# Start-up work of the first trips moved between VectorE, ScalarE and GpSimd: table copy, second rotation of trip 0, first decay scans, residual order

A Trainium2 kernel in raw Bass, reviewed for correctness before it was run.

## The reference

~~~python
import numpy as np
import jax
import jax.numpy as jnp
def _softmax(x, axis=-1):
    return jax.nn.softmax(x, axis=axis)
def _gelu(x):
    return jax.nn.gelu(x, approximate=True)
def _silu(x):
    return jax.nn.silu(x)
def _sigmoid(x):
    return jax.nn.sigmoid(x)
def _layernorm(x, axis=-1, eps=1e-05):
    m = jnp.mean(x, axis=axis, keepdims=True)
    v = jnp.var(x, axis=axis, keepdims=True)
    return (x - m) / jnp.sqrt(v + eps)
def _scatter_add(tgt, idx, src, axis=0):
    return tgt.at[idx].add(src)
def _segment_sum(src, seg, n):
    return jax.ops.segment_sum(src, seg, n)
kernel_name = 'mk_decoder_postln_d1_seqx_r2_dc2866'
def setup_inputs(seed: int=0):
    np.random.seed(seed)
    _w = jnp.asarray
    def _rec_inputs():
        import jax
        import jax.numpy as jnp
        _rk = jax.random.key(seed)
        x = -0.000125 + 0.9999 * jax.random.normal(jax.random.fold_in(_rk, 1), (16, 256, 512), jnp.float32)
        _lenS = 256 - jax.random.randint(jax.random.fold_in(_rk, 7), (16,), 0, max(1, 256 // 4) + 1, jnp.int32)
        _lenS2 = 256 - jax.random.randint(jax.random.fold_in(_rk, 8), (16,), 0, max(1, 256 // 4) + 1, jnp.int32)
        _ctx_1024P = jax.random.normal(jax.random.fold_in(_rk, 11), (16, 16, 512), jnp.float32)
        _ctx_1024c = jax.random.dirichlet(jax.random.fold_in(_rk, 511), 0.3 * jnp.ones((16,), jnp.float32), (16, 256))
        _ctx_1024t = jnp.einsum('bsk,bkd->bsd', _ctx_1024c, _ctx_1024P)
        _ctx_1024t = _ctx_1024t * jax.lax.rsqrt(jnp.mean(jnp.square(_ctx_1024t)) + 1e-12) * 0.953939
        ctx_1024 = -1.52775e-05 + 0.999936 * (_ctx_1024t + 0.3 * jax.random.normal(jax.random.fold_in(_rk, 611), (16, 256, 512), jnp.float32))
        return (x, ctx_1024)
    x, ctx_1024 = _rec_inputs()
    def _L0_attn_setup():
        import jax, jax.numpy as jnp
        import numpy as np
        import math
        B, L, HID, NH = (4, 2048, 512, 8)
        DH = HID // NH
        THETA = 10000.0
        def _rope_tables(seq_len, dh):
            half = dh // 2
            inv_freq = 1.0 / THETA ** (jnp.arange(half, dtype=jnp.float32) / half)
            freqs = jnp.arange(seq_len, dtype=jnp.float32)[:, None] * inv_freq[None, :]
            return (jnp.cos(freqs), jnp.sin(freqs))
        def _apply_rope(x, cos, sin):
            half = x.shape[-1] // 2
            x1, x2 = (x[..., :half], x[..., half:2 * half])
            c = cos[None, None]
            s = sin[None, None]
            return jnp.concatenate([x1 * c - x2 * s, x1 * s + x2 * c], axis=-1)
        key = jax.random.key(seed)
        ks = jax.random.split(key, 9)
        def xav(k, sh):
            lim = math.sqrt(6.0 / (sh[0] + sh[1]))
            return jax.random.uniform(k, sh, jnp.float32, -lim, lim)
        return {'x': jax.random.normal(ks[0], (B, L, HID), jnp.float32), 'norm_w': jnp.ones((HID,), jnp.float32), 'Wq': xav(ks[1], (HID, HID)), 'Wk': xav(ks[2], (HID, HID)), 'Wv': xav(ks[3], (HID, HID)), 'Wbeta': xav(ks[4], (NH, HID)), 'bbeta': jnp.full((NH,), 2.0, jnp.float32), 'Wig': xav(ks[5], (NH, HID)), 'big': jnp.zeros((NH,), jnp.float32), 'Wog': xav(ks[6], (NH, HID)), 'bog': jnp.zeros((NH,), jnp.float32), 'Wout': xav(ks[7], (HID, HID)), 'bout': jnp.zeros((HID,), jnp.float32)}
    _L0_attn_all = _L0_attn_setup()
    _L0_attn_in = {k: v for k, v in _L0_attn_all.items() if k in ('norm_w', 'Wq', 'Wk', 'Wv', 'Wbeta', 'bbeta', 'Wig', 'big', 'Wog', 'bog', 'Wout', 'bout')}
    del _L0_attn_all
    def _L0_xattn_setup():
        import jax, jax.numpy as jnp
        import numpy as np
        DECAY = 0.9
        key = jax.random.key(seed)
        k1, k2, k3 = jax.random.split(key, 3)
        B, S, D = (8, 2048, 512)
        q = jax.random.normal(k1, (B, S, D), dtype=jnp.float32)
        k = jax.random.normal(k2, (B, S, D), dtype=jnp.float32)
        v = jax.random.normal(k3, (B, S, D), dtype=jnp.float32)
        return {'q': q, 'k': k, 'v': v}
    _L0_xattn_all = _L0_xattn_setup()
    _L0_xattn_in = {k: v for k, v in _L0_xattn_all.items() if k in ()}
    del _L0_xattn_all
    def _L0_ffn_setup():
        import jax, jax.numpy as jnp
        import numpy as np
        MICRO_BATCHES = 4
        NUM_EXPERTS = 8
        EPS = 1e-05
        key = jax.random.key(seed)
        ks = jax.random.split(key, 8)
        B, S, D = (8, 1024, 512)
        E, F = (NUM_EXPERTS, 4 * D)
        x = jax.random.normal(ks[0], (B, S, D), dtype=jnp.float32)
        gamma = jnp.ones((D,), jnp.float32)
        beta = jnp.zeros((D,), jnp.float32)
        gate_w = jax.random.normal(ks[1], (E, D), jnp.float32) * (1.0 / np.sqrt(D))
        w1 = jax.random.normal(ks[2], (E, D, F), jnp.float32) * (1.0 / np.sqrt(D))
        b1 = jnp.zeros((E, F), jnp.float32)
        w2 = jax.random.normal(ks[3], (E, F, D), jnp.float32) * (1.0 / np.sqrt(F))
        b2 = jnp.zeros((E, D), jnp.float32)
        return {'x': x, 'gamma': gamma, 'beta': beta, 'gate_w': gate_w, 'w1': w1, 'b1': b1, 'w2': w2, 'b2': b2}
    _L0_ffn_all = _L0_ffn_setup()
    _L0_ffn_in = {k: v for k, v in _L0_ffn_all.items() if k in ('gamma', 'beta', 'gate_w', 'w1', 'b1', 'w2', 'b2')}
    del _L0_ffn_all
    return {'x': x, 'ctx_1024': ctx_1024, 'L0_attn_norm_w': _L0_attn_in['norm_w'], 'L0_attn_Wq': _L0_attn_in['Wq'], 'L0_attn_Wk': _L0_attn_in['Wk'], 'L0_attn_Wv': _L0_attn_in['Wv'], 'L0_attn_Wbeta': _L0_attn_in['Wbeta'], 'L0_attn_bbeta': _L0_attn_in['bbeta'], 'L0_attn_Wig': _L0_attn_in['Wig'], 'L0_attn_big': _L0_attn_in['big'], 'L0_attn_Wog': _L0_attn_in['Wog'], 'L0_attn_bog': _L0_attn_in['bog'], 'L0_attn_Wout': _L0_attn_in['Wout'], 'L0_attn_bout': _L0_attn_in['bout'], 'L0_ffn_gamma': _L0_ffn_in['gamma'], 'L0_ffn_beta': _L0_ffn_in['beta'], 'L0_ffn_gate_w': _L0_ffn_in['gate_w'], 'L0_ffn_w1': _L0_ffn_in['w1'], 'L0_ffn_b1': _L0_ffn_in['b1'], 'L0_ffn_w2': _L0_ffn_in['w2'], 'L0_ffn_b2': _L0_ffn_in['b2']}
def reference(x, ctx_1024, L0_attn_norm_w, L0_attn_Wq, L0_attn_Wk, L0_attn_Wv, L0_attn_Wbeta, L0_attn_bbeta, L0_attn_Wig, L0_attn_big, L0_attn_Wog, L0_attn_bog, L0_attn_Wout, L0_attn_bout, L0_ffn_gamma, L0_ffn_beta, L0_ffn_gate_w, L0_ffn_w1, L0_ffn_b1, L0_ffn_w2, L0_ffn_b2):
    import jax
    import jax.numpy as jnp
    def _L0_attn_ref(x, norm_w, Wq, Wk, Wv, Wbeta, bbeta, Wig, big, Wog, bog, Wout, bout):
        import jax, jax.numpy as jnp
        import numpy as np
        import math
        B, L, HID, NH = (4, 2048, 512, 8)
        DH = HID // NH
        THETA = 10000.0
        def _rope_tables(seq_len, dh):
            half = dh // 2
            inv_freq = 1.0 / THETA ** (jnp.arange(half, dtype=jnp.float32) / half)
            freqs = jnp.arange(seq_len, dtype=jnp.float32)[:, None] * inv_freq[None, :]
            return (jnp.cos(freqs), jnp.sin(freqs))
        def _apply_rope(x, cos, sin):
            half = x.shape[-1] // 2
            x1, x2 = (x[..., :half], x[..., half:2 * half])
            c = cos[None, None]
            s = sin[None, None]
            return jnp.concatenate([x1 * c - x2 * s, x1 * s + x2 * c], axis=-1)
        Bq, Lq, _ = x.shape
        h = x * jax.lax.rsqrt(jnp.mean(x * x, axis=-1, keepdims=True) + 1e-06) * norm_w
        def heads(W):
            return jnp.einsum('bld,ed->ble', h, W).reshape(Bq, Lq, NH, DH).transpose(0, 2, 1, 3)
        q, k, v = (heads(Wq), heads(Wk), heads(Wv))
        cos, sin = _rope_tables(Lq, DH)
        q = _apply_rope(q, cos, sin)
        k = _apply_rope(k, cos, sin)
        def gate(W, b):
            return jax.nn.sigmoid(jnp.einsum('bld,hd->blh', h, W) + b).transpose(0, 2, 1)
        beta, ig, og = (gate(Wbeta, bbeta), gate(Wig, big), gate(Wog, bog))
        scale = 1.0 / math.sqrt(DH)
        qT = q.transpose(2, 0, 1, 3)
        kT = k.transpose(2, 0, 1, 3)
        vT = v.transpose(2, 0, 1, 3)
        fT = beta.transpose(2, 0, 1)
        gT = ig.transpose(2, 0, 1)
        oT = og.transpose(2, 0, 1)
        M0 = jnp.zeros((Bq, NH, DH, DH), x.dtype)
        def step(M, inp):
            q_t, k_t, v_t, f_t, g_t, o_t = inp
            M = M * f_t[..., None, None] + g_t[..., None, None] * scale * (k_t[..., :, None] * v_t[..., None, :])
            y_t = jnp.einsum('bhd,bhde->bhe', q_t, M) * o_t[..., None]
            return (M, y_t)
        _, yT = jax.lax.scan(step, M0, (qT, kT, vT, fT, gT, oT))
        y = yT.transpose(1, 0, 2, 3).reshape(Bq, Lq, HID)
        return jnp.einsum('bld,ed->ble', y, Wout) + bout
    def _L0_xattn_ref(q, k, v):
        import jax, jax.numpy as jnp
        import numpy as np
        DECAY = 0.9
        kv = jnp.swapaxes(k * v, 0, 1)
        def step(r, kv_t):
            r = DECAY * r + kv_t
            return (r, r)
        r0 = jnp.zeros(q.shape[:1] + q.shape[2:], dtype=q.dtype)
        _, rs = jax.lax.scan(step, r0, kv)
        return q * jnp.swapaxes(rs, 0, 1)
    def _L0_ffn_ref(x, gamma, beta, gate_w, w1, b1, w2, b2):
        import jax, jax.numpy as jnp
        import numpy as np
        MICRO_BATCHES = 4
        NUM_EXPERTS = 8
        EPS = 1e-05
        B, S, D = x.shape
        E = w1.shape[0]
        xf = x.reshape(MICRO_BATCHES, -1, D)
        T = xf.shape[1]
        mu = jnp.mean(xf, axis=-1, keepdims=True)
        var = jnp.mean(jnp.square(xf - mu), axis=-1, keepdims=True)
        xn = (xf - mu) * jax.lax.rsqrt(var + EPS) * gamma + beta
        _logits = jnp.einsum('mtd,ed->mte', xn, gate_w)
        _ = jax.lax.top_k(_logits, 2)
        tpe = T // E
        xe = xn.reshape(MICRO_BATCHES, E, tpe, D)
        h = jax.nn.gelu(jnp.einsum('metd,edf->metf', xe, w1) + b1[None, :, None, :], approximate=False)
        y = jnp.einsum('metf,efd->metd', h, w2) + b2[None, :, None, :]
        out = xf + y.reshape(MICRO_BATCHES, T, D)
        return out.reshape(B, S, D)
    x = _layernorm(x + _L0_attn_ref(x, L0_attn_norm_w, L0_attn_Wq, L0_attn_Wk, L0_attn_Wv, L0_attn_Wbeta, L0_attn_bbeta, L0_attn_Wig, L0_attn_big, L0_attn_Wog, L0_attn_bog, L0_attn_Wout, L0_attn_bout), axis=-1)
    x = _layernorm(x + _L0_xattn_ref(x, ctx_1024, ctx_1024), axis=-1)
    x = _layernorm(x + _L0_ffn_ref(x, L0_ffn_gamma, L0_ffn_beta, L0_ffn_gate_w, L0_ffn_w1, L0_ffn_b1, L0_ffn_w2, L0_ffn_b2), axis=-1)
    return x
_drawn_inputs = setup_inputs
def setup_inputs(seed=0):
    import zlib
    import numpy as np
    out = dict(_drawn_inputs(seed))
    spreads = {'L0_attn_norm_w': (1.0, 0.2),
     'L0_attn_bbeta': (2.0, 0.2),
     'L0_attn_big': (0.0, 0.507),
     'L0_attn_bog': (0.0, 0.563),
     'L0_attn_bout': (0.0, 0.1),
     'L0_ffn_gamma': (1.0, 0.2),
     'L0_ffn_beta': (0.0, 0.1),
     'L0_ffn_b1': (0.0, 0.1),
     'L0_ffn_b2': (0.0, 0.1)}
    factors = {}
    for name, (base, spread) in spreads.items():
        noise = np.random.default_rng([zlib.crc32(name.encode()), seed]).standard_normal(out[name].shape)
        drawn = base * np.exp(spread * noise) if base else spread * noise
        out[name] = jnp.asarray(drawn.astype(out[name].dtype))
    for name, factor in factors.items():
        out[name] = (out[name] * factor).astype(out[name].dtype)
    return out
~~~

## The kernel before

This version passed the check below.

Parts that the change does not touch are left out, as marked.

~~~python
import math
from contextlib import ExitStack
import numpy as np
import concourse.bass as bass
from concourse import mybir
F32 = mybir.dt.float32
F32R = mybir.dt.float32r
ALU = mybir.AluOpType
ACT = mybir.ActivationFunctionType
P = 128
B, L, D = 16, 256, 512
NH, DH = 8, 64
HALF = DH // 2
NT = L // P
KC = D // P
WARM_UP = 13
E, F = 8, 2048
NM = 4
FC = F // P
SC = 4
CS = FC // SC
SLAB = F // SC
NG = 3 * NH
SCANS = {3: (0, 1), 5: (2, 3, 4), 7: (5, 6, 7)}
LOW_ROW = 32
DW = P + L
RMS_EPS, LN_EPS = 1e-6, 1e-5
DECAY, THETA = 0.9, 10000.0
SBUF_FROM = 16512
# ... lines 30 to 59 left out
def layer_program(nc, scope, x, xT, ctx_in, norm_w, wT, wgT, bg, woutT, bout, gamma, beta, w1, b1, w2, b2,
                  rope, decay, out):
    f_dram = nc.dram_tensor("f_dram", [2, NH * L], F32, kind="Internal").ap()
    rms_dram = nc.dram_tensor("rms_dram", [2, L], F32, kind="Internal").ap()
    x2_dram = nc.dram_tensor("x2_dram", [B * NT, P, D], F32, kind="Internal").ap()
    x2_view = x2_dram.rearrange("(m t) p d -> t p m d", t=E)
    out_view = out.rearrange("b (j p) d -> (b j) p d", p=P).rearrange("(m t) p d -> t p m d", t=E)
    T = NM * P
# ... lines 68 to 74 left out
    def bank(name, cols=512):
        return scope.enter_context(nc.psum_tensor(name, [P, cols], F32))
    def sem(name):
        return scope.enter_context(nc.semaphore(name))
# ... lines 79 to 172 left out
    CONSTS = 3
    W_GATES = KC
    W_OF = {2: W_GATES + KC, 0: W_GATES + 2 * KC, 1: W_GATES + 3 * KC}
    W_OUT = W_GATES + 4 * KC
# ... lines 177 to 256 left out
    with nc.Block() as block:
        @block.sync
        def _(sp):
# ... lines 260 to 281 left out
            def spread_f(b):
                sp.wait_ge(gates_done, b.after(1, 1))
                sp.dma_start(f_dram[b.odd].rearrange("(h t) -> h t", h=NH), gates[0:NH, :]).then_inc(f_stored, 16)
                sp.wait_ge(f_stored, b.after(16, 16))
                if b.n == 1:
                    sp.wait_ge(decay_done, NH)
                rows = f_dram[b.odd].rearrange("(h t) -> h t", h=NH)
                sp.dma_start(f_all[:, :, P:DW], rows.partition_broadcast(P)).then_inc(f_in, 16)
# ... lines 290 to 294 left out
            load_w(1)
            sp.dma_start(memory_raw[:], decay).then_inc(tables_in, 16)
            load_xT(Step(1))
            load_x(Step(1))
            sp.dma_start(bout_all[:, 0, :], bout.partition_broadcast(P)).then_inc(tables_in, 16)
            sp.dma_start(wout_raw[:], woutT.rearrange("(k p) n -> p k n", p=P)).then_inc(w_in[3], 16)
            spread_f(Step(0))
# ... lines 302 to 366 left out
            load_w1(ahead, 0)
            sp.wait_ge(decay_done, last.after(NH, NH))
            load_w2(ahead, 0)
            sp.wait_ge(qk_turned, last.after(2 * NT, 2 * NT))
# ... lines 371 to 386 left out
        def _(act):
# ... lines 388 to 397 left out
            def x_high(b):
                act.wait_ge(xT_in, b.after(16, 16))
                if b.n >= 2:
                    act.wait_ge(qk_mm, (b - 2).after(NT, NT))
                act.activation(xT_hi[b.odd], xT_raw[:], ACT.Copy).then_inc(xT_hi_done, 1)
            def scale_rope(b):
                act.wait_ge(rms_done, b.after(1, 1))
                if b.n >= 1:
                    act.wait_ge(rope_done, (b - 1).after(NT, NT))
                else:
                    act.wait_ge(rope_in, 16)
                for j in range(NT):
                    act.activation(rope_x[:, j, :], rope_sb[:, j, :], ACT.Copy,
                                   scale=rms[:, b.odd, j:j + 1]).then_inc(rope_scaled, 1)
            act.wait_ge(ident_zero, 9)
# ... lines 413 to 415 left out
            for k in range(KC):
                act.activation(wg_hi[:, k, :], wg_raw[:, k, :], ACT.Copy, scale=normw[:, k:k + 1]).then_inc(w_hi, 1)
            def weights_high(n):
                act.wait_ge(w_in[n], 16)
                for k in range(KC):
                    if n < 3:
                        act.activation(wqkv_hi[:, k, n * D:(n + 1) * D], w_raw[n][:, k, :], ACT.Copy,
                                       scale=normw[:, k:k + 1]).then_inc(w_hi, 1)
                    else:
                        act.activation(wout_hi[:, k, :], wout_raw[:, k, :], ACT.Copy).then_inc(w_hi, 1)
            def y_high(b, c):
                act.wait_ge(y_mm, b.after(KC, c + 1))
                if b.n >= 1 and c == 0:
                    act.wait_ge(out_mm, (b - 1).after(NT, NT))
                act.activation(yT_hi[:, c, :], value_bank(b, c)[:, 0:L], ACT.Copy).then_inc(y_hi_done, 1)
            def gate_low(b):
                act.wait_ge(gates_ps, b.after(1, 1))
                if b.n >= 1:
                    act.wait_ge(gates_done, (b - 1).after(1, 1))
                act.activation(gates_sum[:], gate_ps[LOW_ROW:LOW_ROW + NG, 0:L], ACT.Copy).then_inc(gates_low_out, 1)
            def gate(b):
                act.wait_ge(gates_summed, b.after(1, 1))
                if b.n >= 1:
                    act.wait_ge(f_stored, (b - 1).after(16, 16))
                    if b.n >= 2:
                        act.wait_ge(decay_done, (b - 1).after(NH, NH))
                    act.wait_ge(gates_turned, (b - 1).after(1, 1))
                act.activation(gates[:], gates_sum[:], ACT.Sigmoid, bias=gate_bias[:]).then_inc(gates_done, 1)
            def keep_qkT(b, j):
                if b.n >= 1 and j == 0:
                    act.wait_ge(s_mm, (b - 1).after(NH, NH))
                for n, dst in enumerate((qT, kT)):
                    act.wait_ge(qk_turned, b.after(2 * NT, 2 * j + n + 1))
                    act.activation(dst[:, :, j * P:(j + 1) * P], turn[n][:].rearrange("p (k t) -> p k t", k=KC),
                                   ACT.Copy).then_inc(qkT_done, 1)
            def square_ctx(b):
                act.wait_ge(ctx_loaded[b.odd], b.pair(16, 16))
                if b.n == 0:
                    act.wait_ge(tables_in, 16 * 2)
                for j in range(NT):
                    c = c_sb[b.odd][:, j, :]
                    act.activation(c, c, ACT.Square, scale=shrink[:, j:j + 1]).then_inc(ctx_squared, 1)
                act.wait_ge(ctx_squared, b.after(NT, NT))
                if b.n == 0:
                    act.wait_ge(w_lo, W_OUT)
                act.activation(ctx_hi, c_sb[b.odd][:], ACT.Copy).then_inc(ctx_hi_done, 1)
            def grow_memory(b):
                for j in range(NT):
                    act.wait_ge(mem_mm, b.after(NT, j + 1))
                    if j == 0:
                        act.wait_ge(ctx_lo_done, b.after(1, 1))
                    act.activation(c_sb[b.odd][:, j, :], memory(b)[j], ACT.Identity, bias=one[:],
                                   scale=grow[:, j:j + 1]).then_inc(mem_grown, 1)
            def scale_x2(b):
                act.wait_ge(shift_done, b.after(1, 1))
                for j in range(NT):
                    act.activation(res[:, j, :], res[:, j, :], ACT.Identity, bias=shift[:, j:j + 1],
                                   scale=rstd[:, j:j + 1]).then_inc(x2_done, 1)
            def body(b):
                if (b - 1).within(B) and b.n <= B - 1:
                    keep_qkT(b - 1, 1)
                if (b + 1).within(B) and b.n >= 0:
                    if b.n >= 1:
                        x_high(b + 1)
                    square_x(b + 1)
                if b.n == 0:
                    weights_high(3)
                if 2 <= b.n <= B - 1:
                    square_ctx(b - 1)
                for c in range(KC):
                    if (b - 1).within(B):
                        y_high(b - 1, c)
                    if 1 <= b.n <= B - 1 and c == 0:
                        scale_rope(b)
                    if b.n == 1 and c == 0:
                        square_ctx(b - 1)
                    if (b - 2).within(B) and b.n <= B and c == 0:
                        scale_x2(b - 2)
                    if b.n == B - 1 and c == 2:
                        expert_normalize(Step(0), 0)
                    if b.n == B and c in (1, 3):
                        gelu(Step(0), c // 2)
                if b.n == -1:
                    weights_high(2)
                    square_x(b + 1)
                    weights_high(0)
                    weights_high(1)
                    scale_rope(b + 1)
                if b.within(B):
                    keep_qkT(b, 0)
                if (b + 1).within(B):
                    gate_low(b + 1)
                if b.n == -1:
                    x_high(b + 2)
                if (b + 1).within(B):
# ... lines 511 to 523 left out
            def split_w1(e, s):
# ... lines 525 to 528 left out
                else:
                    act.wait_ge(up_mm, e.after(FC, CS * (s - 1)))
                act.activation(w1_hi[s % 2][:], w1_raw[s % 2][:], ACT.Copy).then_inc(w1_hi_done, 1)
            def split_w2(e, s):
                e, s = slab(e, s)
# ... lines 534 to 537 left out
                else:
                    act.wait_ge(down_mm, e.after(FC, CS * (s - 1)))
                act.activation(w2_hi[s % 2][:], w2_raw[s % 2][:], ACT.Copy).then_inc(w2_hi_done, 1)
            def token_high(e, k):
                act.wait_ge(xn_turned, e.after(KC, k + 1))
                act.activation(turn[k % 2][:], turn[k % 2][:], ACT.Identity, bias=beta_sb[:, k:k + 1],
                               scale=gamma_sb[:, k:k + 1]).then_inc(xnT_done, 1)
                act.wait_ge(xnT_done, e.after(KC, k + 1))
                act.activation(xnT_hi[e.odd][:, k, :], turn[k % 2][:], ACT.Copy).then_inc(xnT_hi_done, 1)
            def expert_normalize(e, n):
                src, dst = ((x2, xn), (e_res, e_res))[n]
# ... lines 549 to 579 left out
        def _(pool):
# ... lines 581 to 597 left out
            def rms_scale(b):
# ... lines 599 to 602 left out
                scale = rms[:, b.odd, :]
                pool.tensor_tensor(scale, sumsq[:], rms_eps[:], ALU.add).then_inc(rms_pre, 1)
                pool.wait_ge(rms_pre, b.after(1, 1))
                pool.tensor_tensor(scale, scale, minus_half[:], ALU.pow).then_inc(rms_done, 1)
# ... lines 607 to 614 left out
            def norm_scale(b):
                pool.wait_ge(mean_done[1], b.after(NT, NT))
                if b.n >= 1:
                    pool.wait_ge(x2_done, (b - 1).after(NT, NT))
                pool.tensor_tensor(shift[:], mean_var[0][:, :, 1], ln_eps[:], ALU.add).then_inc(eps_scaled, 1)
                pool.wait_ge(eps_scaled, b.after(2, 1))
                pool.tensor_tensor(shift[:], shift[:], ln_eps[:], ALU.mult).then_inc(eps_scaled, 1)
                pool.wait_ge(eps_scaled, b.after(2, 2))
                pool.tensor_tensor(rstd[:], mean_var[1][:, :, 1], shift[:], ALU.add).then_inc(var_eps, 1)
                pool.wait_ge(var_eps, b.after(1, 1))
                pool.tensor_tensor(rstd[:], rstd[:], minus_half[:], ALU.pow).then_inc(rstd_done, 1)
                pool.tensor_tensor(shift[:], mean_var[1][:, :, 0], minus_one[:, 0:NT], ALU.mult).then_inc(minus_mean, 1)
                pool.wait_ge(rstd_done, b.after(1, 1))
                pool.wait_ge(minus_mean, b.after(1, 1))
                pool.tensor_tensor(shift[:], shift[:], rstd[:], ALU.mult).then_inc(shift_done, 1)
            def context_low(b):
                pool.wait_ge(ctx_hi_done, b.after(1, 1))
# ... lines 632 to 634 left out
            def rotate(b, j):
                pool.wait_ge(rope_done, b.after(NT, j + 1))
                a = rot_a[j]
                if b.n == 0:
                    pool.wait_ge(gates_tok, NT + 1)
                pool.tensor_tensor(a, a, rot_b[j], ALU.add).then_inc(rot_done, 1)
                pool.wait_ge(rot_done, b.after(NT, j + 1))
                q = rot_a[j][:, 0:D].rearrange("p (h d) -> p h d", h=NH)
                o = o_tok[:, b.odd, j, :].unsqueeze(2).broadcast_to([P, NH, DH])
                pool.tensor_tensor(q, q, o, ALU.mult).then_inc(qo_done, 1)
            def residual(b):
                pool.wait_ge(x_in[b.odd], b.pair(16, 16))
                if b.n == 0:
                    pool.wait_ge(tables_in, 16 * 2)
                if b.n >= 2:
                    pool.wait_ge(res_done, (b - 2).after(NT, NT))
                pool.tensor_tensor(xb[b.odd][:], x_sb[b.odd][:], bout_all[:].broadcast_to([P, NT, D]), ALU.add).then_inc(xb_done, 1)
            def body(b):
                if b.n == -1:
                    x_low(b + 1)
                if b.n == 0:
                    x_low(b + 1)
                    rotate(b, 0)
                if (b + 1).within(B):
                    rms_scale(b + 1)
                    if b.n >= 1:
                        x_low(b + 1)
                if (b - 2).within(B):
                    norm_scale(b - 2)
                if b.n == B:
                    split_w2(Step(0), 0)
                if (b - 1).within(B):
                    context_low(b - 1)
                if b.n == 1:
                    residual(b)
                if b.within(B) and b.n >= 1:
                    rotate(b, 0)
                if b.n == B - 1:
                    expert_scale(Step(0), 0)
                if b.n == 0:
                    residual(b)
                if b.within(B):
                    rotate(b, 1)
                if (b + 1).within(B) and b.n >= 1:
                    residual(b + 1)
                if b.n == B - 1:
                    first_w1_low()
            def expert_scale(e, n):
                pool.wait_ge(e_mean_done[n], e.after(NM, NM))
                pool.tensor_tensor(e_rstd[n][:], e_mean_var[n][:, :, 1], e_ln_eps[:], ALU.add).then_inc(e_var_eps[n], 1)
                pool.tensor_tensor(e_shift[n][:], e_mean_var[n][:, :, 0], minus_one[:], ALU.mult).then_inc(e_minus_mean[n], 1)
                pool.wait_ge(e_var_eps[n], e.after(1, 1))
                pool.tensor_tensor(e_rstd[n][:], e_rstd[n][:], e_minus_half[:], ALU.pow).then_inc(e_rstd_done[n], 1)
                pool.wait_ge(e_minus_mean[n], e.after(1, 1))
                pool.wait_ge(e_rstd_done[n], e.after(1, 1))
                pool.tensor_tensor(e_shift[n][:], e_shift[n][:], e_rstd[n][:], ALU.mult).then_inc(e_shift_done[n], 1)
            def add_b2(e):
                pool.wait_ge(x2_in, e.after(16, 16))
                pool.wait_ge(b2_in, e.after(16, 16))
                pool.wait_ge(xn_done, e.after(NM, NM))
                if e.n >= 1:
                    pool.wait_ge(e_res_done, e.after(NM, 0))
                else:
                    pool.wait_ge(u_done, NT * B)
                pool.tensor_tensor(x2b[:], x2[:], b2_all[:].broadcast_to([P, NM, D]), ALU.add).then_inc(x2b_half, 1)
                pool.wait_ge(x2b_half, e.after(1, 1))
                pool.tensor_tensor(x2b[:], x2b[:], x2[:], ALU.add).then_inc(x2b_done, 1)
            def first_w1_low():
                pool.wait_ge(w1_hi_done, 1)
# ... lines 704 to 730 left out
            for m in range(NM):
                pool.wait_ge(e_mean_done[1], last.after(NM, m + 1))
                scale = e_rstd[1][:, m:m + 1]
                pool.tensor_tensor(scale, e_mean_var[1][:, m, 1:2], e_ln_eps[:, m:m + 1], ALU.add).then_inc(e_var_eps[1], 1)
                pool.wait_ge(e_var_eps[1], last.after(1, m + 1))
                pool.tensor_tensor(scale, scale, e_minus_half[:, m:m + 1], ALU.pow).then_inc(e_rstd_done[1], 1)
        @block.vector
        def _(dve):
            dve.wait_ge(const_in, 16 * CONSTS)
            for k in range(KC):
                dve.wait_ge(w_hi, k + 1)
                dve.scalar_tensor_tensor(out=wg_lo[:, k, :], in0=wg_raw[:, k, :], scalar=normw[:, k:k + 1],
                                         in1=wg_hi[:, k, :].bitcast(F32), op0=ALU.mult, op1=ALU.subtract).then_inc(w_lo, 1)
            def weights_low(n, ks=range(KC)):
                for k in ks:
                    dve.wait_ge(w_hi, KC + (1, 2, 0, 3)[n] * KC + k + 1)
                    if n < 3:
                        cols = slice(n * D, (n + 1) * D)
                        dve.scalar_tensor_tensor(out=wqkv_lo[:, k, cols], in0=w_raw[n][:, k, :], scalar=normw[:, k:k + 1],
                                                 in1=wqkv_hi[:, k, cols].bitcast(F32), op0=ALU.mult,
                                                 op1=ALU.subtract).then_inc(w_lo, 1)
                    else:
                        dve.tensor_tensor(wout_lo[:, k, :], wout_raw[:, k, :], wout_hi[:, k, :].bitcast(F32),
                                          ALU.subtract).then_inc(w_lo, 1)
            def sum_gates(b):
                dve.wait_ge(gates_low_out, b.after(1, 1))
                dve.tensor_tensor(gates_sum[:], gate_ps[0:NG, 0:L], gates_sum[:], ALU.add).then_inc(gates_added, 1)
                dve.wait_ge(gates_added, b.after(1, 1))
                if b.n <= 1:
                    dve.tensor_tensor(gates_sum[:], gate_ps[0:NG, L:2 * L], gates_sum[:], ALU.mult).then_inc(gates_summed, 1)
                else:
                    dve.wait_ge(rms_in, (b - 2).after(16, 16))
                    dve.tensor_tensor(gates_sum[:], gates_sum[:], rms_rows[:], ALU.mult).then_inc(gates_summed, 1)
            def token_gates(b):
                dve.wait_ge(gates_turned, b.after(1, 1))
                if b.n >= 1:
                    dve.wait_ge(v_done, (b - 1).after(NT, NT))
                if b.n >= 2:
                    dve.wait_ge(qo_done, (b - 2).after(NT, NT))
                tok = gate_ps[:, L:L + NT * NG].rearrange("p (j g) -> p j g", g=NG)
                for j in range(NT):
                    dve.tensor_scalar(g_tok[:, j, :], tok[:, j, NH:2 * NH], rms[:, b.odd, j:j + 1], float(DH) ** -0.5,
                                      ALU.mult, ALU.mult).then_inc(gates_tok, 1)
                dve.tensor_copy(o_tok[:, b.odd], tok[:, :, 2 * NH:NG]).then_inc(gates_tok, 1)
            def clear_f(b):
                dve.wait_ge(f_in, b.after(32, 32))
                if b.n == 0:
                    dve.wait_ge(ident_made, 3)
                dve.memset(f_all[:, :, P:P + 1], 0.0).then_inc(f_cleared, 1)
            def scan(b, n):
                dve.wait_ge(f_cleared, b.after(1, 1))
                if b.n >= 1:
                    dve.wait_ge(probs_done, (b - 1).after(NH, n + 1))
                dve.tensor_tensor_scan(decays[:, n, :], f_all[:, n, :], diag[:], 0.0, ALU.mult, ALU.add).then_inc(decay_done, 1)
            def gate_v(b, j):
                dve.wait_ge(v_mm, b.after(NT, j + 1))
                dve.wait_ge(gates_tok, b.after(NT + 1, NT + 1))
                if b.n >= 2 and j == 0:
                    dve.wait_ge(y_mm, (b - 2).after(KC, KC))
                src = y_ps if b.n == 0 and j == 1 else v_ps
                dve.tensor_tensor(v_sb[b.odd][:, j, :].rearrange("p (h d) -> p h d", h=NH),
                                  src[:].rearrange("p (h d) -> p h d", h=NH),
                                  g_tok[:, j, :].unsqueeze(2).broadcast_to([P, NH, DH]), ALU.mult).then_inc(v_done, 1)
            def rope_parts(b, j):
                dve.wait_ge(qk_mm, b.after(NT, j + 1))
                dve.wait_ge(rope_scaled, b.after(NT, j + 1))
                if b.n >= 1:
                    dve.wait_ge(qk_turned, (b - 1).after(2 * NT, 2 * NT))
                src = qk_ps[:].rearrange("p (h d) -> p h d", d=DH)
                a = rot_a[j].rearrange("p (h d) -> p h d", d=DH)
                s = rot_b[j].rearrange("p (h d) -> p h d", d=DH)
                def table(lo, hi):
                    return rope_x[:, j:j + 1, lo:hi].broadcast_to([P, 2 * NH, hi - lo])
                dve.tensor_tensor(a, src, table(0, DH), ALU.mult)
                dve.tensor_tensor(s[:, :, 0:HALF], src[:, :, HALF:DH], table(DH, DH + HALF), ALU.mult)
                dve.tensor_tensor(s[:, :, HALF:DH], src[:, :, 0:HALF], table(DH + HALF, 2 * DH), ALU.mult).then_inc(rope_done, 1)
            def weigh(b, n):
                dve.wait_ge(s_mm, b.after(NH, n + 1))
                dve.wait_ge(decay_done, b.after(NH, n + 1))
                if n >= 4:
                    dve.wait_ge(y_mm, b.after(KC, (n - 4) // 2 + 1))
                elif b.n >= 1:
                    dve.wait_ge(y_mm, (b - 1).after(KC, (n + 4) // 2 + 1))
                dve.tensor_tensor(probs[:, n % 4, :], score_banks(b)[n % 2][:, 0:DW], decays[:, n, :], ALU.mult).then_inc(probs_done, 1)
            def y_low(b, c):
                dve.wait_ge(y_hi_done, b.after(KC, c + 1))
                dve.tensor_tensor(yT_lo[:, c, :], value_bank(b, c)[:, 0:L], yT_hi[:, c, :].bitcast(F32),
                                  ALU.subtract).then_inc(y_lo_done, 1)
            def add_residual(b, j):
                if b.n >= 1 and j == 0:
                    dve.wait_ge(x2_stored, (b - 1).after(16, 16))
                dve.wait_ge(xb_done, b.after(1, 1))
                dve.wait_ge(out_mm, b.after(NT, j + 1))
                dve.tensor_tensor(res[:, j, :], out_banks(b)[j][:], xb[b.odd][:, j, :], ALU.add).then_inc(res_done, 1)
            def norm_stats(b, n):
                made, seen = ((res_done, stats_done), (u_done, stats2_done))[n]
                if n == 0 and b.n >= 1:
                    dve.wait_ge(eps_scaled, (b - 1).after(2, 1))
                elif n == 1 and b.n >= 1:
                    dve.wait_ge(minus_mean, (b - 1).after(1, 1))
                    dve.wait_ge(var_eps, (b - 1).after(1, 1))
                for j in range(NT):
                    dve.wait_ge(made, b.after(NT, j + 1))
                    dve.bn_stats(stats[:, j, :], res[:, j, :]).then_inc(seen, 1)
                dve.wait_ge(seen, b.after(NT, NT))
                dve.memset(moment[:], 0.0)
                for j in range(NT):
                    dve.bn_aggr(mean_var[n][:, j, :], stats[:, j, :]).then_inc(mean_done[n], 1)
            def add_memory(b):
                dve.wait_ge(mean_done[0], b.after(NT, NT))
                for j in range(NT):
                    dve.wait_ge(mem_grown, b.after(NT, j + 1))
                    dve.scalar_tensor_tensor(out=res[:, j, :], in0=res[:, j, :], scalar=mean_var[0][:, j, 0:1],
                                             in1=c_sb[b.odd][:, j, :], op0=ALU.subtract, op1=ALU.mult).then_inc(u_done, 1)
            def body(b):
                if b.n == B + 1:
                    add_memory(b - 2)
                    norm_stats(b - 2, 1)
                for n in range(NH):
                    if (b - 2).within(B) and b.n <= B and n == (b.n == B):
                        add_memory(b - 2)
                        norm_stats(b - 2, 1)
                    if (b - 1).within(B) and n % 2 == 0:
                        weigh(b - 1, n)
                        weigh(b - 1, n + 1)
                    if b.n == 1 and n == 0:
                        scan(b - 1, 4)
                        scan(b - 1, 5)
                    if b.n == 1 and n == 2:
                        scan(b - 1, 6)
                        scan(b - 1, 7)
                        weights_low(3)
                    if b.n == 0 and n == 2:
                        rope_parts(b, 0)
                    if b.within(B) and n == 2:
                        token_gates(b)
                        gate_v(b, 0)
                    if (b - 1).within(B) and b.n != B and n in (3, 5, 7):
                        y_low(b - 1, (n - 3) // 2)
                    if b.n == B and n in (3, 5, 7):
                        y_low(b - 1, (n - 3) // 2)
                    if b.n == B and n == 7:
                        split_hidden(Step(0), 0)
                    if b.n == B - 1 and n == 1:
                        token_stats(range(0, NM - 1))
                    if b.n == B - 1 and n == 2:
                        token_stats(range(NM - 1, NM))
                    if b.n == B - 1 and n == 4:
                        token_means()
                    if b.n == 0 and n == 0:
                        dve.wait_ge(w_lo, W_OF[1])
                    if b.n == 0 and n == 3:
                        gate_v(b, 1)
                        rope_parts(b, 1)
                        clear_f(b)
                    if b.within(B) and n == 3 and b.n != 0:
                        rope_parts(b, 0)
                        clear_f(b)
                    if b.within(B) and b.n != 0:
                        for m in SCANS.get(n, ()):
                            scan(b, m)
                    if b.within(B) and n == 6 and b.n != 0:
                        gate_v(b, 1)
                if (b - 1).within(B):
                    y_low(b - 1, KC - 1)
                if b.within(B) and b.n != 0:
                    rope_parts(b, 1)
                if b.n == -1:
                    weights_low(2)
                    weights_low(0)
                    weights_low(1)
                if (b + 1).within(B):
                    sum_gates(b + 1)
                if b.n == B:
                    split_hidden(Step(0), 1)
                if (b - 1).within(B):
                    for j in range(NT):
                        add_residual(b - 1, j)
                        if b.n == B - 1:
                            token_low(Step(0), 2 * j)
                            token_low(Step(0), 2 * j + 1)
                    norm_stats(b - 1, 0)
                if b.n == 0:
                    dve.wait_ge(qo_done, b.after(NT, NT))
                    for m in range(0, 4):
                        scan(b, m)
                if b.n == -1:
                    dve.wait_ge(tables_in, 16 * 2)
                    dve.tensor_copy(sums[:].rearrange("p a t -> p (a t)"), memory_raw[:, 0:2 * P]).then_inc(sums_made, 1)
            def token_stats(ms):
                dve.wait_ge(x2_in, 16)
                for m in ms:
                    dve.bn_stats(e_stats[0][:, m, :], x2[:, m, :]).then_inc(e_stats_done[0], 1)
            def token_means():
                dve.wait_ge(e_stats_done[0], NM)
                dve.memset(moment[:], 0.0)
                for m in range(NM):
                    dve.bn_aggr(e_mean_var[0][:, m, :], e_stats[0][:, m, :]).then_inc(e_mean_done[0], 1)
            def expert_stats(e, n):
                src = (x2, e_res)[n]
                if n == 0:
                    dve.wait_ge(x2_in, e.after(16, 16))
                for m in range(NM):
                    if n == 1:
                        dve.wait_ge(e_res_done, e.after(NM, m + 1))
                    dve.bn_stats(e_stats[n][:, m, :], src[:, m, :]).then_inc(e_stats_done[n], 1)
                dve.wait_ge(e_stats_done[n], e.after(NM, NM))
                dve.memset(moment[:], 0.0)
                for m in range(NM):
                    dve.bn_aggr(e_mean_var[n][:, m, :], e_stats[n][:, m, :]).then_inc(e_mean_done[n], 1)
            def token_low(e, k):
                dve.wait_ge(xnT_hi_done, e.after(KC, k + 1))
                dve.tensor_tensor(xnT_lo[e.odd][:, k, :], turn[k % 2][:], xnT_hi[e.odd][:, k, :].bitcast(F32), ALU.subtract)\
                    .then_inc(xnT_lo_done, 1)
            def split_hidden(e, c):
                dve.wait_ge(gelu_done, e.after(FC, c + 1))
# ... lines 947 to 955 left out
            def finish(e):
                dve.wait_ge(out_stored, e.after(16, 0))
                for m in range(NM):
                    dve.wait_ge(tile_mm, m + 1)
                    dve.tensor_tensor(e_res[:, m, :], acc[m][:], x2b[:, m, :], ALU.add).then_inc(e_res_done, 1)
                    dve.wait_ge(e_res_done, e.after(NM, m + 1))
                    dve.bn_stats(e_stats[1][:, m, :], e_res[:, m, :]).then_inc(e_stats_done[1], 1)
# ... lines 963 to 967 left out
            def finish_norm(e, m):
                dve.wait_ge(e_rstd_done[1], e.after(1, m + 1))
                dve.tensor_scalar(e_res[:, m, :], e_res[:, m, :], e_mean_var[1][:, m, 0:1], e_rstd[1][:, m:m + 1],
                                  ALU.subtract, ALU.mult).then_inc(out_done, 1)
            def expert_residual(e):
                dve.wait_ge(down_mm, e.after(FC, FC))
# ... lines 974 to 976 left out
                for m in range(NM):
                    dve.tensor_tensor(e_res[:, m, :], acc[m][:], x2b[:, m, :], ALU.add).then_inc(e_res_done, 1)
            def expert(e, more):
                for c in range(FC):
# ... lines 981 to 996 left out
        def _(pe):
# ... lines 998 to 1022 left out
            def rms_on_rows(b):
                pe.wait_ge(rms_done, b.after(1, 1))
                for j in range(NT):
                    mm = pe.matmul(gate_ps[0:NG, L + j * P:L + (j + 1) * P], rms[:, b.odd, j:j + 1].broadcast_to([P, NG]),
                                   ident[:], start=True, stop=True)
                mm.then_inc(gates_ps, 1)
# ... lines 1029 to 1034 left out
            def project_share(b, g):
# ... lines 1036 to 1047 left out
                elif k == 0 and n == 0 and j == 0 and b.n == 1:
                    pe.wait_ge(rope_done, (b - 1).after(NT, NT))
                elif k == 0 and n == 0 and j == 0 and b.n >= 2:
                    pe.wait_ge(mem_grown, (b - 2).after(NT, NT))
                elif k == 0 and n == 0 and j == 1:
                    pe.wait_ge(rope_done, b.after(NT, 1))
                if b.n == 0 and j == 0:
                    pe.wait_ge(w_lo, W_OF[n] - KC + k + 1)
# ... lines 1056 to 1063 left out
            def turn_qk(b, j):
                    pe.wait_ge(qo_done, b.after(NT, j + 1))
                    for n in range(2):
                        if j == 1 and b.n == B - 1 and b.i is None:
# ... lines 1068 to 1070 left out
                        elif b.n >= 1:
                            pe.wait_ge(probs_done, (b - 1).after(NH, NH))
                        else:
                            pe.wait_ge(ident_made, 3)
                        for k in range(KC):
                            mm = pe.transpose(turn[n][:, k * P:(k + 1) * P],
                                              rot_a[j][:, n * D + k * P:n * D + (k + 1) * P], ident[:])
                        mm.then_inc(qk_turned, 1)
            def scores(b, c):
                if c == 0:
                    pe.wait_ge(qkT_done, b.after(2 * NT, 2 * NT))
                if c >= 1:
                    pe.wait_ge(probs_done, b.after(NH, 2 * c))
                halves = (slice(0, DH), slice(DH, 2 * DH))
                for rows, bank in zip(halves, score_banks(b)):
# ... lines 1086 to 1088 left out
            def weighted_values(b, c):
# ... lines 1090 to 1094 left out
                v = v_sb[b.odd]
                pe.wait_ge(probs_done, b.after(NH, 2 * c + 2))
                for n in (2 * c, 2 * c + 1):
                    rows = slice(n % 2 * DH, (n % 2 + 1) * DH)
# ... lines 1099 to 1145 left out
            def cross_memory(b):
                if b.n == 0:
                    pe.wait_ge(sums_made, 1)
                pe.wait_ge(ctx_lo_done, b.after(1, 1))
                if (b + 1).within(B):
                    pe.wait_ge(rope_done, (b + 1).after(NT, NT))
                else:
                    pe.wait_ge(mem_grown, NT * (B - 1))
                now, later = memory(b)
                pe.matmul(now, sums[:, 0, :], ctx_hi[:, 0, :], start=True, stop=False)
                pe.matmul(now, sums[:, 0, :], ctx_lo[:, 0, :], start=False, stop=True).then_inc(mem_mm, 1)
                pe.matmul(later, sums[:, 0, :], ctx_hi[:, 1, :], start=True, stop=False)
                pe.matmul(later, sums[:, 0, :], ctx_lo[:, 1, :], start=False, stop=False)
                pe.matmul(later, sums[:, 1, :], ctx_hi[:, 0, :], start=False, stop=False)
                pe.matmul(later, sums[:, 1, :], ctx_lo[:, 0, :], start=False, stop=True).then_inc(mem_mm, 1)
            def body(b):
                for n in range(NH):
# ... lines 1163 to 1261 left out
def kernel(**inputs):
# ... lines 1263 to 1281 left out
    aps = {k: nc.dram_tensor(f"in_{k}", v.shape, mybir.dt.from_np(v.dtype), kind="ExternalInput").ap()
           for k, v in arrays.items()}
    out = nc.dram_tensor("out_0", (B, L, D), F32, kind="ExternalOutput").ap()
# ... lines 1285 to 1288 left out
~~~

## The change

The change shortens the pipeline's start-up. ScalarE takes over the rounding copy of the context sums. VectorE rotates the second half of trip 0 itself in `first_rotation`, so it no longer waits for GpSimd before the first decay scans. Scans 0 and 1 and the low part of the output weights move earlier, scans 2 to 5 follow at the end of trip 0, and GpSimd takes its residual additions in an order that stays clear of VectorE's scans.

~~~diff
--- before.py
+++ after.py
@@ -479,8 +479,10 @@
                         x_high(b + 1)
                     square_x(b + 1)
                 if b.n == 0:
                     weights_high(3)
+                    act.wait_ge(tables_in, 16 * 2)
+                    act.activation(sums[:].rearrange("p a t -> p (a t)"), memory_raw[:, 0:2 * P], ACT.Copy).then_inc(sums_made, 1)
                 if 2 <= b.n <= B - 1:
                     square_ctx(b - 1)
                 for c in range(KC):
                     if (b - 1).within(B):
@@ -662,19 +664,20 @@
                 if (b - 2).within(B):
                     norm_scale(b - 2)
                 if b.n == B:
                     split_w2(Step(0), 0)
+                if b.n == 1:
+                    residual(b)
                 if (b - 1).within(B):
                     context_low(b - 1)
-                if b.n == 1:
-                    residual(b)
                 if b.within(B) and b.n >= 1:
                     rotate(b, 0)
                 if b.n == B - 1:
                     expert_scale(Step(0), 0)
                 if b.n == 0:
+                    pool.wait_ge(decay_done, 2)
                     residual(b)
-                if b.within(B):
+                if b.within(B) and b.n >= 1:
                     rotate(b, 1)
                 if (b + 1).within(B) and b.n >= 1:
                     residual(b + 1)
                 if b.n == B - 1:
@@ -803,8 +806,15 @@
                     return rope_x[:, j:j + 1, lo:hi].broadcast_to([P, 2 * NH, hi - lo])
                 dve.tensor_tensor(a, src, table(0, DH), ALU.mult)
                 dve.tensor_tensor(s[:, :, 0:HALF], src[:, :, HALF:DH], table(DH, DH + HALF), ALU.mult)
                 dve.tensor_tensor(s[:, :, HALF:DH], src[:, :, 0:HALF], table(DH + HALF, 2 * DH), ALU.mult).then_inc(rope_done, 1)
+            def first_rotation(b, j):
+                dve.wait_ge(rope_done, b.after(NT, j + 1))
+                dve.tensor_tensor(rot_a[j], rot_a[j], rot_b[j], ALU.add).then_inc(rot_done, 1)
+                dve.wait_ge(rot_done, b.after(NT, j + 1))
+                q = rot_a[j][:, 0:D].rearrange("p (h d) -> p h d", h=NH)
+                o = o_tok[:, b.odd, j, :].unsqueeze(2).broadcast_to([P, NH, DH])
+                dve.tensor_tensor(q, q, o, ALU.mult).then_inc(qo_done, 1)
             def weigh(b, n):
                 dve.wait_ge(s_mm, b.after(NH, n + 1))
                 dve.wait_ge(decay_done, b.after(NH, n + 1))
                 if n >= 4:
@@ -853,14 +863,10 @@
                     if (b - 1).within(B) and n % 2 == 0:
                         weigh(b - 1, n)
                         weigh(b - 1, n + 1)
                     if b.n == 1 and n == 0:
-                        scan(b - 1, 4)
-                        scan(b - 1, 5)
-                    if b.n == 1 and n == 2:
                         scan(b - 1, 6)
                         scan(b - 1, 7)
-                        weights_low(3)
                     if b.n == 0 and n == 2:
                         rope_parts(b, 0)
                     if b.within(B) and n == 2:
                         token_gates(b)
@@ -880,10 +886,14 @@
                     if b.n == 0 and n == 0:
                         dve.wait_ge(w_lo, W_OF[1])
                     if b.n == 0 and n == 3:
                         gate_v(b, 1)
+                        weights_low(3)
+                        clear_f(b)
+                        scan(b, 0)
+                        scan(b, 1)
                         rope_parts(b, 1)
-                        clear_f(b)
+                        first_rotation(b, 1)
                     if b.within(B) and n == 3 and b.n != 0:
                         rope_parts(b, 0)
                         clear_f(b)
                     if b.within(B) and b.n != 0:
@@ -910,14 +920,10 @@
                             token_low(Step(0), 2 * j)
                             token_low(Step(0), 2 * j + 1)
                     norm_stats(b - 1, 0)
                 if b.n == 0:
-                    dve.wait_ge(qo_done, b.after(NT, NT))
-                    for m in range(0, 4):
+                    for m in range(2, 6):
                         scan(b, m)
-                if b.n == -1:
-                    dve.wait_ge(tables_in, 16 * 2)
-                    dve.tensor_copy(sums[:].rearrange("p a t -> p (a t)"), memory_raw[:, 0:2 * P]).then_inc(sums_made, 1)
             def token_stats(ms):
                 dve.wait_ge(x2_in, 16)
                 for m in ms:
                     dve.bn_stats(e_stats[0][:, m, :], x2[:, m, :]).then_inc(e_stats_done[0], 1)
~~~

## The check

The check is the build for the chip, then a run in the instruction-level simulator with its race detector on. The run must end, and the outputs must be finite and agree with the reference within bounds. The ways it can end:

A. it passes
B. a data race: two accesses to the same memory (SBUF, PSUM or DRAM) that nothing orders, a PSUM bank conflict among them
C. a semaphore race: a wait that different increments can meet, or an increment or clear that is not ordered with a wait and can change what the wait sees
D. deadlock or hang: instructions wait on each other for ever, whether the build finds the cycle, the simulator stops, or the run times out
E. NaN or inf turns up in an output or on the way
F. wrong values: finite, but they differ from the reference by more than the check allows
G. a read of memory that was never written or still holds another tile's data, or an access out of bounds
H. the build refuses the kernel: no space, an operand or instruction that the hardware rules do not allow, or a check of the builder such as low-precision accumulation
I. the chip stops the program with an error

## The review, before the run

**Rotation semaphores (highest risk).** Before, GpSimd alone incremented `rot_done` and `qo_done`, so each count named one tile. Now trip 0 has two producers: GpSimd runs `rotate(0, 0)` and VectorE runs `first_rotation(0, 1)`, both on the same semaphores.

- GpSimd waits `rot_done >= 1` after its own add. VectorE's add of tile 1 also increments `rot_done`.
- VectorE waits `rot_done >= 2`, which needs both adds. This is sound. It also puts VectorE's multiply after GpSimd's add, but not after GpSimd's multiply.
- PE waits `pe.wait_ge(qo_done, b.after(NT, j + 1))`, which is 1 for `turn_qk(0, 0)`. GpSimd's multiply of tile 0 or VectorE's multiply of tile 1 can supply that 1. In the second case PE would transpose `rot_a[0]` before its gate multiply.

The question is what holds VectorE back until GpSimd has finished tile 0. Before `first_rotation`, VectorE waits on:
- `v_mm`, from PE;
- `w_hi` 17 to 20, from ScalarE;
- `f_in` 32, from DMA;
- `ident_made` 3, from set-up;
- `qk_mm` 2, from PE;
- `rope_scaled` 2, from ScalarE;
- its own `gates_tok`, `f_cleared` and `rope_done`.

None of these visibly comes from GpSimd's tile 0. PE's second q/k projection waits `rope_done` 1, not `qo_done` 1. An order exists only if PE issues `turn_qk(0, 0)` before that projection ends. The PE body is not shown. In later trips `turn_qk` waits for all `probs_done` of the trip before, which suggests it stands after the projection shares. In time GpSimd should win easily, since VectorE has four weight subtractions, two scans and `rope_parts(0, 1)` first. Time is not an order for a race detector.

**Decay scans.** For trip 0 they run 0, 1, then 2 to 5, then 6, 7, so `decay_done` still reaches 8 in index order. `weigh(0, n)` needs n+1, and scans 6 and 7 are issued at n = 0 of trip 1, before `weigh(0, 6)`. `spread_f(1)` waits for 8 before it overwrites `f_all`. Safe.

**Dropped `qo_done` wait before the scans.** The scans read `f_all` and `diag` and write `decays`. None of these is a rotation tile, and later trips scan beside rotations. The wait looks like scheduling.

**`pool.wait_ge(decay_done, 2)`.** Scan 1 needs `gate_v(0, 1)`, `weights_low(3)` and `clear_f(0)`. These lead to PE, ScalarE and the DMA of gates 0, none of which needs `residual(0)`. No cycle seen.

**`weights_low(3)` earlier.** It waits for `w_hi` 17 to 20 from ScalarE's `weights_high(3)`, which stands at trip 0 and does not depend on VectorE's later work. `w_lo` still ends at 20 = `W_OUT`, and `square_ctx(0)` waits for that. Its order after sets 2, 0 and 1 is unchanged.

**`sums`.** ScalarE waits `tables_in` 32, both DMAs, then makes the one `sums_made` increment that `cross_memory(0)` waits for. Copy into the rounded dtype is already used for `wout_hi`. One doubt remains: if the allocation, which is not shown, lays `memory_raw` or `sums` over something VectorE writes or reads in trip 0, the old VectorE program order is lost.

**Residual order.** `residual(1)` still follows `residual(0)`, which holds the `tables_in` wait. `xb[1]` is first written here and `add_residual` waits for `xb_done`. Safe as far as shown.

**`first_rotation` operands.** It waits `rope_done` 2 before reading. `gate_v` already waited `gates_tok` 3, which covers `o_tok`. PE's transpose of tile 1 waits `qo_done` 2, which needs both multiplies. `rope_parts(1, j)` waits `qk_turned` 4. The arithmetic is the same, so values should not move.

The place that deserves the least trust is the wait for `qo_done` 1, with `rot_done` 1 next to it: two engines' unordered increments can meet either.

Chances: A 35, B 9, C 47, D 4, E 0.5, F 2, G 1, H 1, I 0.5.

Forecast: C.

## The result

The version failed with a semaphore race.

~~~text
SemaphoreRace: DVE (I-2227) increments semaphore 143:rot_done from 1 to 2 and is not ordered after Pool (I-1623)'s wait for it >= 1, which can be met by Pool (I-1621) (incremented it to 1) and also by this update: on hardware the wait may pass after either.
~~~

## The repair

A later version passed the same check. Against the failing version:

~~~diff
--- before.py
+++ after.py
@@ -803,18 +803,19 @@
                 a = rot_a[j].rearrange("p (h d) -> p h d", d=DH)
                 s = rot_b[j].rearrange("p (h d) -> p h d", d=DH)
                 def table(lo, hi):
                     return rope_x[:, j:j + 1, lo:hi].broadcast_to([P, 2 * NH, hi - lo])
                 dve.tensor_tensor(a, src, table(0, DH), ALU.mult)
                 dve.tensor_tensor(s[:, :, 0:HALF], src[:, :, HALF:DH], table(DH, DH + HALF), ALU.mult)
                 dve.tensor_tensor(s[:, :, HALF:DH], src[:, :, 0:HALF], table(DH + HALF, 2 * DH), ALU.mult).then_inc(rope_done, 1)
             def first_rotation(b, j):
                 dve.wait_ge(rope_done, b.after(NT, j + 1))
+                dve.wait_ge(qo_done, b.after(NT, j))
                 dve.tensor_tensor(rot_a[j], rot_a[j], rot_b[j], ALU.add).then_inc(rot_done, 1)
                 dve.wait_ge(rot_done, b.after(NT, j + 1))
                 q = rot_a[j][:, 0:D].rearrange("p (h d) -> p h d", h=NH)
                 o = o_tok[:, b.odd, j, :].unsqueeze(2).broadcast_to([P, NH, DH])
                 dve.tensor_tensor(q, q, o, ALU.mult).then_inc(qo_done, 1)
             def weigh(b, n):
                 dve.wait_ge(s_mm, b.after(NH, n + 1))
                 dve.wait_ge(decay_done, b.after(NH, n + 1))
                 if n >= 4:
~~~

## Why

**The fault.** Before the change GpSimd was the only engine that incremented `rot_done` and `qo_done`. Its program order made each count stand for one tile. The change takes `rotate(0, 1)` away from GpSimd (`if b.within(B) and b.n >= 1:`) and gives that tile to VectorE. The new `first_rotation` increments the same two semaphores:

- `dve.tensor_tensor(rot_a[j], rot_a[j], rot_b[j], ALU.add).then_inc(rot_done, 1)`
- `dve.tensor_tensor(q, q, o, ALU.mult).then_inc(qo_done, 1)`

GpSimd still runs `rotate(0, 0)`. It adds, increments `rot_done`, and then runs `pool.wait_ge(rot_done, b.after(NT, j + 1))`, which is a wait for 1 at trip 0, tile 0.

**The message, counted out.** `rotate(0, 0)` is the first GpSimd code that touches `rot_done`, because `body` at trip -1 calls no `rotate`. I-1621, which brings the semaphore to 1, is therefore the add of tile 0, and I-1623 holds the wait for 1. VectorE increments `rot_done` only in `first_rotation`, which is called once, so I-2227 is the add of tile 1.

In the run the order was the intended one: the add of tile 0 made 1 and VectorE's add made 2. The checker objects that nothing forces it. The wait for 1 is satisfied by either increment, and I-2227 is not ordered after the wait.

**Why nothing ordered them.** Ahead of its add, VectorE had waited for PE results, ScalarE results, DMAs, the set-up count `ident_made` and its own counts. In `first_rotation` itself, ahead of the add, it waited only for `rope_done`, which VectorE increments. The race report shows that none of these leads back to GpSimd's wait in `rotate(0, 0)`. The new `pool.wait_ge(decay_done, 2)` runs the other way: it holds GpSimd behind VectorE's scans, and it stands after `rotate(0, 0)`.

`qo_done` had the same shape. PE's `pe.wait_ge(qo_done, b.after(NT, j + 1))` is a wait for 1 at trip 0, tile 0. VectorE's multiply of tile 1 could have supplied that 1 while GpSimd's multiply of tile 0 was still outstanding. VectorE's wait for `rot_done` 2 covers both adds but not GpSimd's multiply.

**The repair.** One line is added, before VectorE's add:

`dve.wait_ge(qo_done, b.after(NT, j))`

With j = 1 at trip 0 this is a wait for 1. VectorE's own increment of `qo_done` comes later in its program, so only GpSimd's multiply of tile 0 can meet it. That multiply stands after GpSimd's wait on `rot_done`. VectorE's add is therefore ordered after the wait that the message names.

The same line covers `qo_done`. VectorE can raise it only from 1 to 2, so a count of 1 again means that tile 0 is finished.

This cures the race by adding the missing order. It brings no cycle: `rotate(0, 0)` needs `rope_done` 1 and `gates_tok` 3, both made by VectorE earlier in its order, and GpSimd reaches `rotate(0, 0)` before its wait on `decay_done`. The repaired version passed.

The repair touches nothing else. The copy of `sums` on ScalarE, the new scan order, the earlier `weights_low(3)` and the moved residuals all stand in the version that passed, so none of them made this check fail. Giving VectorE's tile its own pair of semaphores would also separate the counts, but waits that expect NT counts per trip would have to follow (not run).

**Not settled.** The printed message names `rot_done` alone. Whether it would also have reported `qo_done` is not shown.

## On a chip

It could do harm, though only if VectorE got through its long run of work ahead of `first_rotation` before GpSimd finished tile 0: PE could then pass its wait for `qo_done` 1 and transpose `rot_a[0]` before the gate multiply, giving wrong values. An early pass of the `rot_done` wait alone may do less, because the Trainium skill's GPSIMD Engine Reference says each core takes up the next instruction after its own share, and the add and the multiply use the same partitions. This rests on the code and that page; no chip run is shown.

## The review in hindsight

The review was right, and its first section decided it. It saw that "trip 0 has two producers" for `rot_done` and `qo_done`, listed waits that VectorE passes before `first_rotation` (not all of them: `gates_turned` in `token_gates`, a PE result, is missing), and found that none "visibly comes from GpSimd's tile 0". It then refused to let likely timing stand in for order: "Time is not an order for a race detector."

The open point of that section was whether PE's `turn_qk(0, 0)` might order the engines through `qk_mm`. It could not read the PE body, inferred from the `probs_done` wait that the transposes come later, and the report bears out that no such order exists.

One difference is emphasis. Its closing line put `qo_done` first and `rot_done` "next to it", while the tool named `rot_done`. The `rot_done` pair can be read from the printed code of the two engines alone: GpSimd's wait for 1 and VectorE's increment.

## What to carry to other kernels

When part of a loop's work moves to another engine and keeps its semaphore, a count no longer names a particular tile unless something orders the two producers. For every wait on that semaphore, list all the increments that could meet it. Then find a wait that orders the new producer after the old one's increment. A single wait on the old producer's last result, placed before the new producer's first increment, was enough to pass this check.
